# A change to a kernel

A Trainium2 kernel in raw Bass. Each change is traced through the code before it is run; then its result is given, and at the end why.

## The inputs

The reference program's inputs, by name, type and shape:

~~~text
L0_attn_x: float32 [8, 1024, 256]
L0_attn_ln_w: float32 [256]
L0_attn_ln_b: float32 [256]
L0_attn_Wq: float32 [256, 256]
L0_attn_bq: float32 [256]
L0_attn_Wk: float32 [256, 256]
L0_attn_bk: float32 [256]
L0_attn_Wv: float32 [256, 256]
L0_attn_bv: float32 [256]
L0_attn_Wo: float32 [256, 256]
L0_attn_bo: float32 [256]
L0_ffn_gate_w: float32 [256, 8]
L0_ffn_Wg: float32 [8, 256, 512]
L0_ffn_Wu: float32 [8, 256, 512]
L0_ffn_Wd: float32 [8, 512, 256]
~~~

## The kernel

This version passes the check below. Parts that the changes do not touch are left out, as marked.

~~~python
from contextlib import ExitStack
import concourse.bass as bass
import numpy as np
from concourse import mybir
ACT = mybir.ActivationFunctionType
ALU = mybir.AluOpType
AX_X = mybir.AxisListType.X
F32 = mybir.dt.float32
F32R = mybir.dt.float32r
BF16 = mybir.dt.bfloat16
U32 = mybir.dt.uint32
P = 128
LN_EPS = 1e-5
NHEAD = 16
NEXPERT = 8
DMA = 16
HPG = 4
KEYS_W = 32
NPART = 2
LANE = 64
LANES = P // LANE
NPAIR = HPG // LANES
RING = 3
PROBS = 3
KEPT = 3
SCORE_LIMIT = 78.0
VALUE_LIMIT = 20.0
class Tally:
    def __init__(self, sem, per):
        self.sem, self.per, self.base, self.count, self.limit = sem, per, 0, 0, per
    def start(self, n, spans=1):
        self.base, self.count, self.limit = n * self.per, 0, spans * self.per
    def mark(self, instruction):
        instruction.then_inc(self.sem, 1)
        self.count += 1
        assert self.count <= self.limit
# ... lines 37 to 39 left out
    def settle(self, eng, wait=None):
        if wait:
            wait(eng, self.sem, self.base + self.count)
        else:
            eng.wait_ge(self.sem, self.base + self.count)
    def end(self):
        assert self.count == self.limit, (self.count, self.limit)
def build(nc, x, ln_w, ln_b, wq_t, wk_t, wv_t, wo_t, bq, bk, bv, bo, gate_w, wg, wu, wd,
          cos, sin, ident, row0, heads, out):
    T, D = x.shape
    NB = 8
    S = T // NB
    TT = S // P
    DC = D // P
    HALF = S // 2
    HT = HALF // P
    HD = D // NHEAD
    HR = HD // 2
    NG = NHEAD // HPG
    KT = S // P
# ... lines 60 to 63 left out
    SCALE = float(HD) ** -0.5
    E = NEXPERT
    CAP = 2 * S // E
    BE = NB * E
    LISTS = 2 * BE
    F = wg.shape[2]
    FC = F // P
    q_dram = nc.dram_tensor("q_parts", (NB, NPART, 2, HR, NHEAD, S), F32).ap()
    k_dram = nc.dram_tensor("k_parts", (NB, NPART, 2, HR, NHEAD, S), F32).ap()
    shift_dram = nc.dram_tensor("shift_parts", (NB, NG, NPART, HPG * KT, P), F32).ap()
    o_dram = nc.dram_tensor("o_sums", (NB, 2, NG, HPG, 2, HD, HALF), F32).ap()
    rec_dram = nc.dram_tensor("den_recs", (NB, 2, NHEAD, HALF), F32).ap()
    xn_dram = nc.dram_tensor("xn_rows", (T, D), F32).ap()
    outer = ExitStack()
    with outer:
        def sem(name):
            return outer.enter_context(nc.semaphore(name))
        def keep(name, shape, dt):
            return outer.enter_context(nc.sbuf_tensor(name, shape, dt))
        ident_sb = keep("ident_sb", [P, P], F32)
        row0_sb = keep("row0_sb", [LISTS, 1], F32)
# ... lines 85 to 89 left out
def program(nc, ctx, g):
    (T, D, NB, S, TT, DC, HALF, HT, HD, HR, NG, KT, STEPS, ROWS, SHIFT, FULL, SCALE, E, CAP, BE, LISTS, F, FC) = (
        g[k] for k in "T D NB S TT DC HALF HT HD HR NG KT STEPS ROWS SHIFT FULL SCALE E CAP BE LISTS F FC".split())
# ... lines 93 to 96 left out
    UNITS = NB * HALVES // ST
# ... lines 98 to 100 left out
    x, out, q_dram, k_dram, shift_dram, o_dram, rec_dram, xn_dram = (
        g[k] for k in "x out q_dram k_dram shift_dram o_dram rec_dram xn_dram".split())
    ident_sb, row0_sb, affinity, top_gate, top_row = (
# ... lines 104 to 108 left out
    def sem(name):
        return ctx.enter_context(nc.semaphore(name))
    w_hi = [sb(f"w_hi{i}", [P, DC, D], F32R) for i in range(4)]
    w_lo = [sb(f"w_lo{i}", [P, DC, D], F32R) for i in range(4)]
    WQ, WK, WV, WO = range(4)
    cos_sb, sin_sb = sb("cos_sb", [P, S]), sb("sin_sb", [P, S])
    gate_sb = sb("gate_sb", [P, DC, KEYS_W])
    lnw_sb, lnb_sb = sb("lnw_sb", [P, DC]), sb("lnb_sb", [P, DC])
    bq_sb, bk_sb = sb("bq_sb", [P, 2]), sb("bk_sb", [P, 2])
    bv_sb, bo_sb = sb("bv_sb", [P, D]), sb("bo_sb", [P, D])
    minus_half = sb("minus_half", [P, HT])
    heads_sb, heads_bf = sb("heads_sb", [P, KEYS_W]), sb("heads_bf", [P, KEYS_W], BF16)
# ... lines 121 to 124 left out
    xin, xn, z = (sb(n, [P, HT, D]) for n in ("xin", "xn", "z"))
# ... lines 126 to 129 left out
    grown, offset = sb("grown", [P, KEPT, TT]), sb("offset", [P, KEPT, TT])
    xnT = sb("xnT", [P, DC, HALF])
    znT = sb("znT", [P, DC, HALF])
    zn_hi, zn_lo = sb("zn_hi", [P, DC, S], F32R), sb("zn_lo", [P, DC, S], F32R)
    lg_max, lg_sum, lg_rec = (sb(n, [P, HT]) for n in ("lg_max", "lg_sum", "lg_rec"))
    lg, lg_exp = sb("lg", [P, HT, E]), sb("lg_exp", [P, HT, E])
    qk = sb("qk", [P, 4, HALF])
    rot = sb("rot", [P, 4, HALF])
    square = [sb(f"square{i}", [P, HALF], BF16) for i in range(4)]
    parts = [sb(f"parts{i}", [P, NPART, 2, HALF], F32R) for i in range(2)]
    v_sb = sb("v_sb", [P, KT, D])
    q_stack = [sb(f"q_stack{i}", [P, NPAIR, S], F32R) for i in range(2)]
    k_stack = [sb(f"k_stack{i}", [P, NPAIR, S], F32R) for i in range(2)]
    v_ones = [sb(f"v_ones{i}", [P, KT, HPG, KEYS_W]) for i in range(2)]
# ... lines 144 to 148 left out
    num, rec = sb("num", [P, DC, HALF]), sb("rec", [P, DC, HALF])
# ... lines 150 to 186 left out
        sem(n) for n in ("row_cast", "row_added", "top_merged", "top_spread"))
    w_in, w_high, w_split = sem("w_in"), sem("w_high"), sem("w_split")
    rows_set = sem("rows_set")
    gathered = [sem(f"gathered{i}") for i in range(2)]
    scattered = [sem(f"scattered{i}") for i in range(UNITS)]
    xt_full, x_high, x_split = sem("xt_full"), sem("x_high"), sem("x_split")
# ... lines 193 to 199 stand in the diff
    stats1_done, stats2_done, rstd1_done, rstd2_done = (
# ... lines 201 to 209 stand in the diff
    stack_in = [sem(f"stack_in{i}") for i in range(2)]
    max_full, max_free, max_turned = sem("max_full"), sem("max_free"), sem("max_turned")
    shift_ready, shift_out, shift_in = sem("shift_ready"), sem("shift_out"), sem("shift_in")
# ... lines 213 to 219 left out
    dve_a = Tally(sem("dve_a"), 10)
    dve_b = Tally(sem("dve_b"), 2)
    dve_f = Tally(sem("dve_f"), 4)
    rotated, sq_ready, v_peaked, bound_ready = (sem(n) for n in ("rotated", "sq_ready", "v_peaked", "bound_ready"))
    dve_d = Tally(sem("dve_d"), 8)
    dve_t = Tally(sem("dve_t"), 3 * CAP // 8)
# ... lines 226 to 245 stand in the diff
    NFIRST, NNEXT = len(FIRST_JOBS), len(NEXT_JOBS) + len(PREV_JOBS)
    class Jobs:
        def __init__(self, base, by_cycle, order=None):
            self.base, self.by_cycle = base, by_cycle
            order = order or [by_cycle[c] for c in sorted(by_cycle)]
            self.offset = {job: i for i, job in enumerate(order)}
        def before(self, job):
            return self.base + self.offset[job]
        def done(self, job):
            return self.base + (self.offset[job] + 1)
        def drained(self, job):
# ... lines 257 to 269 stand in the diff
                    sum(by_act(other) == by_act(job) for other in FIRST_JOBS[:self.offset[job] + 1]))
    first_jobs = FirstJobs(0, None, FIRST_JOBS)
    NACT = sum(by_act(job) for job in FIRST_JOBS)
    last_jobs = jobs_of(NB - 1)
# ... lines 274 to 279 stand in the diff
    LOW_CYCLE = (28, 29, 30)
    END_BANKS = {("wo", q): (q // 2, q % 2) for q in range(QUARTERS)}
    ROUTER_CYCLE = (9, 19)
# ... lines 283 to 285 left out
    PARTS_DMA = 2 * DMA
    STACK_DMA = 4 * LANES * DMA
# ... lines 288 to 299 left out
    raw_weights = [probs[0][:, i, :].rearrange("p (c n) -> p c n", c=DC) for i in range(4)]
# ... lines 301 to 303 left out
    def hold(eng, s, value):
        need(eng, s, value)
        if not isinstance(value, int):
            eng.sem_inc(passed, 1)
# ... lines 308 to 311 left out
    def passes_on(eng, *counts):
        for s, n in counts:
            eng.sem_inc(s, n)
# ... lines 315 to 340 stand in the diff
                    sp.dma_start(q_stack[par][row:row + 2 * HD, :, cols].bitcast(F32),
                                 q_dram[b, :, :, :, heads, cols].rearrange("p a i h n -> (p a i) h n"))\
                      .then_inc(loaded, DMA)
                    sp.dma_start(q_stack[par][row + 2 * HD:row + 3 * HD, :, cols].bitcast(F32),
                                 q_dram[b, 0, :, :, heads, cols].rearrange("a i h n -> (a i) h n"))\
                      .then_inc(loaded, DMA)
                if 1 in which:
                    sp.dma_start(k_stack[par][row:row + HD, :, cols].bitcast(F32),
                                 k_dram[b, 0, :, :, heads, cols].rearrange("a i h n -> (a i) h n"))\
                      .then_inc(loaded, DMA)
                    sp.dma_start(k_stack[par][row + HD:row + 3 * HD, :, cols].bitcast(F32),
# ... lines 352 to 360 stand in the diff
                store_part(n, th, src)
        def shift_rows(b, hg, wide):
            u = b * NG + hg
            with sp.If(wide):
                hold(sp, shift_ready, u + 1)
# ... lines 366 to 374 left out
        def store_o(b, il):
            i = b * 2 * NG + il
            hold(sp, o_copied, i + 1)
            to, of = o_dram[b, il % 2, il // 2], o_sb[il % 2]
            sp.dma_start(to[:, 1, 0, :], of[HD:P:KEYS_W, :]).then_inc(o_out[il % 2], DMA)
            for j in range(HPG):
                sp.dma_start(to[j, 0, :, :], of[j * KEYS_W:j * KEYS_W + HD, :]).then_inc(o_out[il % 2], DMA)
# ... lines 382 to 395 left out
        def spread_rec(d, qh):
# ... lines 397 to 400 left out
            for c in range(DC):
                src = rec_dram[d, qh, c * HPC:(c + 1) * HPC].unsqueeze(1).to_broadcast([HPC, HD, HALF])
                sp.dma_start(rec[:, c, :], src).then_inc(sums_in, DMA)
# ... lines 404 to 411 left out
        def load_weights(e):
            for raw, dram in zip(w_raw, (wg, wu, wd)):
                sp.dma_start(raw, dram[e].rearrange("(c p) n -> p c n", p=P)).then_inc(w_in, DMA)
        def attend(b, nxt, prev):
# ... lines 416 to 436 left out
            else:
                sp.wait_ge(xn_out, 2 * DMA * NB)
                sp.wait_ge(side_free, jobs.base)
# ... lines 440 to 454 left out
            load_den(b, 0)
            load_num(b, 0)
            spread_rec(b, 0)
# ... lines 458 to 469 stand in the diff
        attend(NB - 1, None, NB - 2)
        store_o(NB - 1, 2 * NG - 1)
        load_den(NB - 1, 1)
# ... lines 473 to 479 left out
        for e in range(2, E):
            sp.wait_ge(w_split, WEIGHTS * e)
            load_weights(e)
# ... lines 483 to 494 stand in the diff
                           .rearrange("(t p) n -> p t n", p=P)).then_inc(x_in, DMA)
        def deviations(n, th):
            u = 2 * n + th
            pool_a.start(u)
            for stats_done, mv, ve, rstd, rstd_done in ((stats1_done, mv1, ve1, rstd1, rstd1_done),
                                                        (stats2_done, mv2, ve2, rstd2, rstd2_done)):
                hold(pool, stats_done, u + 1)
                pool_a.mark(pool.tensor_scalar(ve[:, :], mv[:, :, 1], LN_EPS, None, ALU.add))
                pool_a.settle(pool, hold)
                pool.tensor_tensor(rstd[:, :], ve[:, :], minus_half[:, :], ALU.pow).then_inc(rstd_done, 1)
            pool_a.end()
# ... lines 506 to 519 left out
        def gather(unit):
            e, bp, par = unit // UNITS, unit % UNITS, unit % 2
# ... lines 522 to 525 left out
            for t in range(ST):
                pool.indirect_dma_start(xs[par][:, t, :], None, xn_dram[:, :],
                                        bass.IndirectOffsetOnAxis(ap=rows_now[bp][:, t:t + 1], axis=0))\
                    .then_inc(gathered[par], DMA)
        def scatter(unit):
            e, bp, par = unit // UNITS, unit % UNITS, unit % 2
# ... lines 532 to 538 left out
        def attend(b, nxt, prev):
# ... lines 540 to 551 left out
            if nxt is not None:
                squares(nxt, 1)
                if nxt + 1 < NB:
# ... lines 555 to 566 stand in the diff
        for b in range(1, NB - 1):
            attend(b, b + 1, b - 1)
        attend(NB - 1, None, NB - 2)
        pool.wait_ge(xn_out, 2 * DMA * NB)
        pool.wait_ge(parts_ready, 2 * NB)
        pool.wait_ge(top_spread, 2)
        pool.wait_ge(side_free, last_jobs.done(("lists",)))
# ... lines 574 to 579 left out
        for bp in range(UNITS):
            pool.wait_ge(scattered[bp], ST * DMA * E)
    @block.scalar
    def _(act):
        def router(n, th):
            act.wait_ge(lg_ready, 2 * n + th + 1)
            act.activation(lg_exp[:, :, :], lg[:, :, :], ACT.Exp).then_inc(lg_exped, 1)
        def high_weights(e, m):
            act.wait_ge(w_in, WEIGHTS * DMA * (e + 1))
            act.copy(we_hi[e % 2][m], w_raw[m]).then_inc(w_high, 1)
        def turned(unit):
            for c in range(DC):
                act.wait_ge(xt_full, DC * unit + c + 1)
                act.copy(x_hi[:, c, :], xt_ps[c]).then_inc(x_high, 1)
        def high(unit, f):
            act.wait_ge(h_done, FC * unit + f + 1)
            act.copy(h_hi[:, f, :], h[f % 2]).then_inc(h_high, 1)
# ... lines 597 to 608 left out
        def attend(b, nxt, prev):
            for s in range(STEPS):
                at = b * STEPS + s
                need(act, pv_done, at - steps_since(s) + 1)
                for i in range(NPAIR):
                    p = NPAIR * s + i
                    act.wait_ge(qk_done, b * PAIRS + p + 1)
                    act.activation(probs[probs_of(s)][:, 2 * i:2 * i + 2, :], score[ring_of(p)][:, :, :], ACT.Exp,
                                   scale=SCALE).then_inc(exp_done, 1)
                for th in range(2):
                    if nxt is not None and s == 2 * ROUTER_CYCLE[th] + 1:
                        router(nxt, th)
                for m in range(WEIGHTS):
                    if nxt is None and s == 2 * WEIGHT_CYCLE[m] + 1:
# ... lines 623 to 663 stand in the diff
            attend(b, b + 1, b - 1)
        attend(NB - 1, None, NB - 2)
        act.wait_ge(parts_out, NB * 2 * PARTS_DMA)
# ... lines 667 to 671 left out
    def _(pe):
        def PASSES(w):
            return (w_hi[w], zn_hi), (w_lo[w], zn_hi), (w_hi[w], zn_lo)
        def turn_half(bank, n, src, ready, th, c):
            pe.wait_ge(ready, 2 * n + th + 1)
# ... lines 677 to 679 left out
        def logits(bank, jobs, th):
            pe.wait_ge(*jobs.drained(("x", th, DC - 1)))
# ... lines 682 to 686 left out
        def project(bank, n, th, k):
            w, a = ((WQ, 0), (WQ, 1), (WK, 0), (WK, 1))[k]
            pe.wait_ge(zn_ready, 2 * n + th + 1)
# ... lines 690 to 694 left out
        def project_v(bank, n, pair):
            pe.wait_ge(zn_ready, 2 * n + 2)
            for t2 in range(2):
                t = 2 * pair + t2
                for i, (wt, zt) in enumerate(PASSES(WV)):
                    for c in range(DC):
                        last = pe.matmul(bank[:, t2 * D:(t2 + 1) * D], zt[:, c, t * P:(t + 1) * P], wt[:, c, :],
                                         start=i == 0 and c == 0, stop=i == 2 and c == DC - 1)
# ... lines 703 to 709 stand in the diff
                for a in range(2):
                    last = pe.matmul(bank[s * KEYS_W:(s + 1) * KEYS_W, :], heads_bf[:, :], square[2 * s + a][:, :],
                                     start=a == 0, stop=a == 1)
            return last
        def turn_peaks(bank, n):
            pe.wait_ge(v_peaked, n + 1)
            if n == 0:
                pe.wait_ge(*first_jobs.drained(("square", 1)))
# ... lines 718 to 742 left out
        def run_job(jobs, job, n, d, bank):
            kind, args = job[0], job[1:]
            if kind in "xz":
                src, ready = (xn, xn_ready) if kind == "x" else (z, z_ready)
                if n == 0 and args[0] == 1:
                    src = late_xn if kind == "x" else late_z
# ... lines 749 to 765 left out
            last.then_inc(side_full, 1)
        def maxima(b, hg, at):
            u, n = b * NG + hg, HPG * KT
            par = hg % 2
# ... lines 770 to 780 left out
            pe.wait_ge(max_free, u * n + n)
            pe.transpose(score[0][0:n, 0, 0:P], row_max[:, :], ident_sb[:, :]).then_inc(max_turned, 1)
            pe.wait_ge(shift_in, (u + 1) * SHIFT_DMA)
# ... lines 784 to 789 stand in the diff
                for w in range(LANES):
                    rows = slice(w * LANE, w * LANE + FULL)
                    last = pe.matmul(score[ring_of(p)][:, w, :], k_stack[par][rows, i, kt * P:(kt + 1) * P],
                                     q_stack[par][rows, i, qh * HALF:(qh + 1) * HALF],
                                     start=True, stop=True)
                last.then_inc(qk_done, 1)
        def weigh(b, s):
            par, kt = (s // (2 * KT)) % 2, s % KT
            if kt == 0:
                need(pe, o_copied, b * 2 * NG + s // KT)
            if s % (2 * KT) == 0:
                pe.wait_ge(v_ones_ready, b * NG + (s // (2 * KT) + 1))
# ... lines 802 to 806 left out
        def attend(b, nxt, prev):
            wide = scores_wide(pe, b)
            jobs = jobs_of(b)
            for c in range(CYCLES):
                if c % KT == 0:
# ... lines 812 to 819 stand in the diff
                scores(b, 2 * c)
                for s in (2 * c - 2, 2 * c - 1):
                    if s >= 0:
                        weigh(b, s)
                    elif prev is not None:
                        weigh(prev, STEPS + s)
                scores(b, 2 * c + 1)
                if c in jobs.by_cycle:
                    job = jobs.by_cycle[c]
# ... lines 829 to 843 stand in the diff
        for b in range(1, NB - 1):
            attend(b, b + 1, b - 1)
        attend(NB - 1, None, NB - 2)
        def turn(unit):
            pe.wait_ge(gathered[unit % 2], ST * DMA * (unit // 2 + 1))
            for c in range(DC):
                need(pe, x_split, DC * unit + c - 1)
                if unit in (2, 3):
                    pe.wait_ge(side_free, end_jobs.done(("wo", 2 * (unit - 2) + c)))
# ... lines 853 to 888 left out
        for unit in range(E * UNITS):
# ... lines 890 to 894 left out
            if unit == 0:
                pe.wait_ge(o_copied, NB * 2 * NG)
                pe.wait_ge(side_free, end_jobs.base)
# ... lines 898 to 903 left out
    def _(dve):
        def stats_of(n, src, mv, done):
# ... lines 906 to 911 left out
            last.then_inc(done, 1)
        def scaled(to, src, mv, rstd, ready=None):
            for t in range(HT):
                last = dve.tensor_scalar(to[:, t, :], src[:, t, :], mv[:, t, 0:1], rstd[:, t:t + 1],
                                         ALU.subtract, ALU.mult)
            last.then_inc(ready, 1)
        def norm1(n, th):
            u = 2 * n + th
            dve_n.start(u)
# ... lines 921 to 928 stand in the diff
            dve.wait_ge(rstd1_done, u + 1)
            kept = (slice(None), n % KEPT, slice(th * HT, (th + 1) * HT))
            dve.tensor_scalar(grown[kept], rstd1[:, :], 1.0, None, ALU.add)
            dve.scalar_tensor_tensor(offset[kept], mv1[:, :, 0], -1.0, rstd1[:, :], ALU.mult, ALU.mult)
            if u > 1:
                dve.wait_ge(xn_out, DMA * u)
            to, of = (late_xn, late_x) if u == 1 else (xn, xin)
            scaled(to, of, mv1, rstd1, xn_ready)
            dve.wait_ge(xn_ready, u + 1)
            stats_of(n, to, mv2, stats2_done)
            dve_n.end()
        def norm3(n, th):
            dve.wait_ge(rstd2_done, 2 * n + th + 1)
            if n == 0 and th == 1:
                scaled(late_z, late_xn, mv2, rstd2, z_ready)
            else:
                scaled(z, xn, mv2, rstd2, z_ready)
        def turned_x(bank, th, c):
            dve.tensor_copy(xnT[:, c, :], bank[:, :]).then_inc(side_free, 1)
        def turned_z(bank, n, th, c, drained):
            if c == 0:
                need(dve, lg_ready, 2 * n + th)
            dve.tensor_scalar(znT[:, c, :], bank[:, :], lnw_sb[:, c:c + 1], lnb_sb[:, c:c + 1],
# ... lines 952 to 967 stand in the diff
            dve.transpose(turned, bank[:, 0:P]).then_inc(side_free, 1)
            dve.wait_ge(*jobs_drained(n, ("logits", th)))
            view = turned.rearrange("p (s e) -> p s e", e=KEYS_W)[:, :, 0:E]
            dve_a.mark(dve.tensor_reduce(lg_max[:, :], view, AX_X, ALU.max))
            dve_a.settle(dve)
            dve.tensor_tensor(lg[:, :, :], view, lg_max[:, :].unsqueeze(2).to_broadcast([P, HT, E]),
                              ALU.subtract).then_inc(lg_ready, 1)
# ... lines 975 to 985 left out
        def biased(bank, k):
            bias = (bq_sb, bk_sb)[k // 2]
            dve.tensor_scalar(qk[:, k, :], bank[:, :], bias[:, k % 2:k % 2 + 1], None, ALU.add)\
               .then_inc(side_free, 1)
        def products(jobs, th, s):
            cols = slice(th * HALF, (th + 1) * HALF)
            dve.wait_ge(*jobs.drained(("qk", th, 2 * s + 1)))
            a, b = qk[:, 2 * s, :], qk[:, 2 * s + 1, :]
# ... lines 994 to 999 stand in the diff
            last = dve.tensor_tensor(qk[:, 2 * s + 1, :], rot[:, 2, :], rot[:, 3, :], ALU.add)
            if s == 1:
                last.then_inc(rotated, 1)
            elif n == 0:
                last.then_inc(half_turned, 1)
            else:
                dve_a.mark(last)
        def norm_peaks(bank, th):
            dve.tensor_reduce(peaks[0:2 * KEYS_W, th:th + 1], bank[0:2 * KEYS_W, :], AX_X, ALU.max)\
               .then_inc(side_free, 1)
        def value_peak(jobs):
            dve.wait_ge(*jobs.drained(("v", KT // 2 - 1)))
            dve.tensor_reduce(peaks[:, 2:3], v_sb[:, :, :].rearrange("p t d -> p (t d)"), AX_X,
                              ALU.max, apply_absolute_value=True).then_inc(v_peaked, 1)
        def limits(bank, n):
# ... lines 1015 to 1018 left out
            dve.tensor_scalar(terms[:, KEYS_W + P:KEYS_W + 2 * P], bank[0:1, 3 * P:4 * P], -LIMIT / VALUE_LIMIT, None,
                              ALU.mult).then_inc(side_free, 1)
# ... lines 1021 to 1023 left out
            to = bound[:, n:n + 1] if isinstance(n, int) else bound[:, bass.ds(n, 1)]
# ... lines 1025 to 1030 left out
        def split(n, th, s):
            u = 2 * n + th
            if s == 0:
                dve.wait_ge(parts_out, u * PARTS_DMA)
                dve_a.settle(dve)
            else:
                dve.wait_ge(rotated, u + 1)
            to, of = parts[s], qk[:, 2 * s:2 * s + 2, :]
            dve_a.mark(dve.tensor_copy(to[:, 0, :, :], of))
            dve_a.settle(dve)
            last = dve.tensor_tensor(to[:, 1, :, :], of, to[:, 0, :, :], ALU.subtract)
            if s == 0:
                dve_a.mark(last)
            else:
# ... lines 1045 to 1051 stand in the diff
            if pair == 0:
                need(dve, v_ones_ready, NG * n)
            for t in range(2):
                last = dve.tensor_tensor(v_sb[:, 2 * pair + t, :], bank[:, t * D:(t + 1) * D], bv_sb[:, :], ALU.add)
            last.then_inc(side_free, 1)
# ... lines 1057 to 1059 left out
        def add_base(bank, d, quarter):
# ... lines 1061 to 1064 left out
            last.then_inc(side_free, 1)
        def affinities_in(bank):
            blocks = P // KEYS_W
            dve.tensor_copy(top_scores.rearrange("l (t s r) -> l t s r", t=blocks, s=HT),
                            bank[0:LISTS, :].rearrange("l (s t r) -> l t s r", s=HT, t=blocks)).then_inc(side_free, 1)
        def order_lists():
# ... lines 1071 to 1077 left out
            dve.tensor_scalar(row_f[own, :], row_f[own, :], row0_sb[own, :], None, ALU.add).then_inc(row_added, 1)
            dve.tensor_scalar(row_f[other, :], row_f[other, :], row0_sb[other, :], float(HALF), ALU.add, ALU.add)\
               .then_inc(row_added, 1)
        def merge_lists(bank):
# ... lines 1082 to 1087 left out
            dve.tensor_tensor(gates_all.rearrange("p e b h -> p h b e"),
                              first_wins.rearrange("p h (b e) -> p h b e", e=E),
                              gates_of[1].rearrange("p h (b e) -> p h b e", e=E), ALU.max).then_inc(top_spread, 1)
            dve.tensor_tensor(first_wins, first_wins, gates_of[1], ALU.is_ge)
            dve.tensor_tensor(first_rows, first_rows, rows_of[1], ALU.subtract).then_inc(top_merged, 1)
            dve.wait_ge(top_merged, 3)
            dve.tensor_tensor(first_rows, first_rows, first_wins, ALU.mult).then_inc(top_merged, 1)
# ... lines 1095 to 1110 left out
        def expert_unit(unit):
            e, bp, par = unit // UNITS, unit % UNITS, unit % 2
# ... lines 1113 to 1138 left out
        def take(jobs, job, n, d, bank):
            kind, args = job[0], job[1:]
            dve.wait_ge(side_full, jobs.done(job))
            if kind == "x":
                turned_x(bank, *args)
            elif kind == "z":
                turned_z(bank, n, *args, jobs.drained(job))
            elif kind == "logits":
                logits(bank, n, *args)
            elif kind == "qk":
                biased(bank, args[1])
            elif kind == "square":
                norm_peaks(bank, *args)
            elif kind == "v":
                values(bank, n, *args)
            elif kind == "peak":
                limits(bank, n)
            elif kind == "wo":
                add_base(bank, d, *args)
            elif kind == "lists":
                merge_lists(bank)
            else:
                affinities_in(bank)
# ... lines 1162 to 1169 left out
        def quarter_split(d, quarter):
            cols = slice(quarter % 2 * 2 * P, (quarter % 2 + 1) * 2 * P)
# ... lines 1172 to 1214 left out
        def attend(b, nxt, prev):
            wide = scores_wide(dve, b)
            jobs = jobs_of(b)
            for c in range(CYCLES):
                if c % KT == 0:
                    with dve.If(wide):
                        maxima(b, c // KT)
                    with dve.Else():
                        passes_on(dve, (max_free, HPG * KT), (dve_b.sem, dve_b.per), (shift_ready, 1))
# ... lines 1224 to 1265 left out
                if c in jobs.by_cycle:
                    take(jobs, jobs.by_cycle[c], nxt, prev, side[:, :])
                if nxt is None and c in LOW_CYCLE:
# ... lines 1269 to 1328 stand in the diff
        attend(NB - 1, None, NB - 2)
        copy_o(NB - 1, 2 * NG - 1)
        turned(0)
        for unit in range(E * UNITS):
            expert_unit(unit)
def kernel(**inputs):
# ... lines 1335 to 1338 left out
    NB, S, D = x.shape
    HD = D // NHEAD
# ... lines 1341 to 1361 left out
    args = {k: nc.dram_tensor(f"in_{k}", v.shape, mybir.dt.from_np(v.dtype), kind="ExternalInput").ap()
# ... lines 1363 to 1367 left out
~~~

## The check

Each version is built for the chip and then run in the instruction-level simulator with its race detector on. The run must end, and the outputs must be finite and agree with the reference within bounds. A version can fail by a data race, a semaphore race, a deadlock, NaN or inf, wrong values, a read of memory that it has not written, or a refusal by the build. The simulator fills memory that was never written with NaN and refuses most reads of bytes that still belong to an earlier tile.

## Change 1, to the kernel above

~~~diff
--- before.py
+++ after.py
@@ -193,7 +193,7 @@
     gate_full, up_full, silu_done, h_done, h_high, h_split = (
         sem(n) for n in ("gate_full", "up_full", "silu_done", "h_done", "h_high", "h_split"))
     down_full, y_scaled = sem("down_full"), sem("y_scaled")
-    const_in, weights_in = sem("const_in"), sem("weights_in")
+    const_in, table_in, weights_in = sem("const_in"), sem("table_in"), sem("weights_in")
     ones_set, zeros_set, heads_set, passed = sem("ones_set"), sem("zeros_set"), sem("heads_set"), sem("passed")
     const_set, weights_split, weights_high = sem("const_set"), sem("weights_split"), sem("weights_high")
     x_in, xn_out = sem("x_in"), sem("xn_out")
@@ -201,9 +201,12 @@
         sem(n) for n in ("stats1_done", "stats2_done", "rstd1_done", "rstd2_done"))
     xn_ready, z_ready = sem("xn_ready"), sem("z_ready")
     side_full, side_free, act_free = sem("side_full"), sem("side_free"), sem("act_free")
-    square_set, gate_cleared, lg_ready = sem("square_set"), sem("gate_cleared"), sem("lg_ready")
+    gate_cleared, lg_ready = sem("gate_cleared"), sem("lg_ready")
     zn_high, parts_high, half_turned = sem("zn_high"), sem("parts_high"), sem("half_turned")
     late_x_in, q_ready, early_in = sem("late_x_in"), sem("q_ready"), sem("early_in")
+    late_in = [sem(n) for n in ("late_q_in", "late_k_in")]
+    part_out = [sem(n) for n in ("q_part_out", "k_part_out")]
+    qk_copied, first_x_in = sem("qk_copied"), sem("first_x_in")
     zn_ready, lg_exped, aff_done = sem("zn_ready"), sem("lg_exped"), sem("aff_done")
     parts_ready, parts_out = sem("parts_ready"), sem("parts_out")
     v_ones_ready = sem("v_ones_ready")
@@ -226,20 +229,21 @@
     pool_a = Tally(sem("pool_a"), 2)
     HPC = P // HD
     QUARTERS = S // (2 * P)
-    CONSTS = 13
+    CONSTS, TABLES = 9, 4
     CYCLES, PAIRS = STEPS // 2, STEPS * NPAIR
     GROUP_PAIRS = PAIRS // NG
     EXTRA_STEP = 51
     assert EXTRA_STEP % 3 == 0 and (STEPS - 1 - EXTRA_STEP) % 3 == 0 and (PAIRS - 2) % RING == 0
     FIRST_JOBS = (("x", 0, 0), ("x", 0, 1), ("z", 0, 0), ("z", 0, 1), ("logits", 0), ("qk", 0, 0), ("qk", 0, 1),
-                  ("x", 1, 0), ("x", 1, 1), ("z", 1, 0), ("z", 1, 1), ("qk", 0, 2), ("qk", 0, 3), ("logits", 1),
-                  ("square", 0), ("v", 0), ("v", 1), ("v", 2), ("v", 3),
-                  ("qk", 1, 0), ("qk", 1, 1), ("qk", 1, 2), ("qk", 1, 3), ("square", 1), ("peak",))
+                  ("x", 1, 0), ("x", 1, 1), ("z", 1, 0), ("z", 1, 1), ("qk", 0, 2), ("qk", 0, 3), ("qk", 1, 2),
+                  ("square", 0), ("qk", 1, 3), ("qk", 1, 0), ("qk", 1, 1), ("v", 0), ("v", 1), ("v", 2), ("v", 3),
+                  ("square", 1), ("logits", 1), ("peak",))
     NEXT_JOBS = {2: ("x", 0, 0), 3: ("x", 0, 1), 4: ("z", 0, 0), 5: ("z", 0, 1), 6: ("logits", 0),
                  7: ("qk", 0, 0), 8: ("qk", 0, 1), 10: ("qk", 0, 2), 11: ("x", 1, 0), 12: ("qk", 0, 3),
                  13: ("x", 1, 1), 14: ("z", 1, 0), 16: ("z", 1, 1), 17: ("logits", 1), 18: ("square", 0),
                  19: ("qk", 1, 0), 20: ("qk", 1, 1), 21: ("qk", 1, 2), 22: ("qk", 1, 3),
                  24: ("v", 0), 25: ("v", 1), 26: ("v", 2), 27: ("v", 3), 28: ("square", 1), 29: ("peak",)}
+    SECOND_JOBS = {c + (c < 9): job for c, job in NEXT_JOBS.items()}
     PREV_JOBS = {9: ("wo", 0), 15: ("wo", 1), 23: ("wo", 2), 30: ("wo", 3)}
     LAST_JOBS = {0: ("top",), 9: ("wo", 0), 15: ("wo", 1), 23: ("wo", 2), 27: ("lists",), 30: ("wo", 3)}
     END_JOBS = (("wo", 0), ("wo", 1), ("wo", 2), ("wo", 3))
@@ -257,13 +261,13 @@
             return side_free, self.done(job)
     def jobs_of(b):
         if isinstance(b, int) and b == 0:
-            return Jobs(NFIRST, NEXT_JOBS)
+            return Jobs(NFIRST, SECOND_JOBS)
         base = b * NNEXT + (NFIRST + len(NEXT_JOBS) - NNEXT)
         if isinstance(b, int) and b == NB - 1:
             return Jobs(base, LAST_JOBS)
         return Jobs(base, {**NEXT_JOBS, **PREV_JOBS})
     def by_act(job):
-        return job[0] in ("x", "qk")
+        return job[0] in ("x", "z", "qk")
     class FirstJobs(Jobs):
         def drained(self, job):
             return ((side_free, act_free)[by_act(job)],
@@ -274,6 +278,8 @@
     end_jobs = Jobs(last_jobs.base + len(LAST_JOBS), None, END_JOBS)
     def jobs_drained(n, job):
         return (first_jobs if n == 0 else jobs_of(n - 1)).drained(job)
+    def first_raw(th, k):
+        return qk[:, k, :] if th == 0 else (rec, num)[k // 2][:, k % 2, :]
     FIRST_BANKS = tuple(score[i][:, w, :] for i in range(RING) for w in range(2)) + (o_ps[:, :], side[:, :])
     WEIGHT_CYCLE = (20, 21, 22)
     LISTS_CYCLE = 25
@@ -315,26 +321,28 @@
     block = ctx.enter_context(nc.Block())
     @block.sync
     def _(sp):
-        consts = ((ident_sb[:, :], g["ident"]), (row0_sb[0:BE, :], g["row0"]), (row0_sb[BE:LISTS, :], g["row0"]),
-                  (cos_sb[:, :], g["cos"]), (sin_sb[:, :], g["sin"]),
-                  (heads_sb[:, :], g["heads"]),
+        consts = ((ident_sb[:, :], g["ident"]),
                   (lnw_sb[:, :], g["ln_w"]),
                   (lnb_sb[:, :], g["ln_b"]),
+                  (gate_sb[:, :, 0:E], g["gate_w"].rearrange("(c p) e -> p c e", p=P)),
                   (bq_sb[:, :], g["bq"]),
                   (bk_sb[:, :], g["bk"]),
+                  (heads_sb[:, :], g["heads"]),
+                  (row0_sb[0:BE, :], g["row0"]), (row0_sb[BE:LISTS, :], g["row0"]))
+        tables = ((cos_sb[:, :], g["cos"]), (sin_sb[:, :], g["sin"]),
                   (bv_sb[:, :], g["bv"].partition_broadcast(P)),
-                  (bo_sb[:, :], g["bo"].partition_broadcast(P)),
-                  (gate_sb[:, :, 0:E], g["gate_w"].rearrange("(c p) e -> p c e", p=P)))
-        assert len(consts) == CONSTS
-        for i, name in enumerate(("wq_t", "wk_t", "wv_t", "wo_t")):
-            sp.dma_start(raw_weights[i], g[name].rearrange("(c p) n -> p c n", p=P)).then_inc(weights_in, DMA)
+                  (bo_sb[:, :], g["bo"].partition_broadcast(P)))
+        assert len(consts) == CONSTS and len(tables) == TABLES
+        sp.dma_start(xin[:, :, :], x[0:HALF, :].rearrange("(t p) n -> p t n", p=P)).then_inc(first_x_in, DMA)
         sp.wait_ge(gate_cleared, 1)
         for to, of in consts:
             sp.dma_start(to, of).then_inc(const_in, DMA)
+        for to, of in tables:
+            sp.dma_start(to, of).then_inc(table_in, DMA)
         def load_stack(b, hg, th=None, which=(0, 1)):
             par = hg % 2
             cols = slice(0, S) if th is None else slice(th * HALF, (th + 1) * HALF)
-            loaded = early_in if th == 0 else stack_in[par]
+            loaded = stack_in[par] if th is None else early_in if th == 0 else late_in[which[0]]
             for w in range(LANES):
                 heads, row = slice(hg * HPG + w, (hg + 1) * HPG, LANES), w * LANE
                 if 0 in which:
@@ -352,9 +360,9 @@
                                  k_dram[b, :, :, :, heads, cols].rearrange("p a i h n -> (p a i) h n"))\
                       .then_inc(loaded, DMA)
         def store_part(n, th, src):
-            dram = (q_dram, k_dram)[src]
+            dram, landed = (q_dram, k_dram)[src], part_out[src] if n == 0 else parts_out
             sp.dma_start(dram[n, :, :, :, :, th * HALF:(th + 1) * HALF].rearrange("p a i h n -> (i h) (p a) n"),
-                         parts[src][:, :, :, :].bitcast(F32).rearrange("k p a n -> k (p a) n")).then_inc(parts_out, DMA)
+                         parts[src][:, :, :, :].bitcast(F32).rearrange("k p a n -> k (p a) n")).then_inc(landed, DMA)
         def store_parts(n, th):
             hold(sp, parts_ready, 2 * n + th + 1)
             for src in range(2):
@@ -458,12 +466,18 @@
             if prev is not None:
                 store_y(prev, 1, jobs)
         sp.wait_ge(ones_set, 4)
-        for th in range(2):
-            for src, ready in enumerate((q_ready, parts_ready)):
-                sp.wait_ge(ready, th + 1)
-                store_part(0, th, src)
-                sp.wait_ge(parts_out, th * PARTS_DMA + (src + 1) * DMA)
-                load_stack(0, 0, th, (src,))
+        for src, ready in enumerate((q_ready, parts_ready)):
+            sp.wait_ge(ready, 1)
+            store_part(0, 0, src)
+        for src in range(2):
+            sp.wait_ge(part_out[src], DMA)
+            load_stack(0, 0, 0, (src,))
+        for src, ready in ((1, parts_ready), (0, q_ready)):
+            sp.wait_ge(ready, 2)
+            store_part(0, 1, src)
+            sp.wait_ge(part_out[src], 2 * DMA)
+            load_stack(0, 0, 1, (src,))
+        passes_on(sp, (parts_out, 2 * PARTS_DMA))
         attend(0, 1, None)
         for b in range(1, NB - 1):
             attend(b, b + 1, b - 1)
@@ -483,12 +497,10 @@
         hold(sp, y_out, 2 * DMA * NB)
     @block.gpsimd
     def _(pool):
-        pool.dma_start(xin[:, :, :], x[0:HALF, :].rearrange("(t p) n -> p t n", p=P)).then_inc(x_in, DMA)
+        pool.memset(gate_sb[:, :, :], 0.0).then_inc(gate_cleared, 1)
         pool.dma_start(late_x, x[HALF:S, :].rearrange("(t p) n -> p t n", p=P)).then_inc(late_x_in, DMA)
-        pool.memset(gate_sb[:, :, :], 0.0).then_inc(gate_cleared, 1)
         pool.memset(minus_half[:, :], -0.5).then_inc(const_set, 1)
-        for i in range(2):
-            pool.memset(v_ones[i][:, :, :, :], 1.0).then_inc(const_set, 1)
+        pool.memset(k_stack[1][:, :, :].bitcast(F32), 1.0).then_inc(ones_set, 1)
         def load_x(n, th):
             hold(pool, xn_ready, 2 * n + th)
             pool.dma_start(xin[:, :, :], x[bass.ds(n * S + th * HALF, HALF), :]
@@ -555,12 +567,16 @@
                     load_x(nxt + 1, 0)
                 hold(pool, side_free, jobs_of(b).done(("v", KT // 2 - 1)))
                 set_v(nxt, 0)
-        hold(pool, const_set, 3)
+        hold(pool, const_set, 1)
         deviations(0, 0)
+        deviations(0, 1)
         store_xn(0, 0)
-        deviations(0, 1)
+        pool.memset(q_stack[1][:, :, :].bitcast(F32), 0.0).then_inc(ones_set, 1)
+        for i in range(2):
+            pool.memset(v_ones[i][:, :, :, :], 1.0).then_inc(const_set, 1)
         store_xn(0, 1)
         load_x(1, 0)
+        hold(pool, const_set, 3)
         hold(pool, *first_jobs.drained(("v", KT // 2 - 1)))
         set_v(0, 0)
         attend(0, 1, None)
@@ -623,41 +639,50 @@
                         act.wait_ge(side_free, last_jobs.base)
                         high_weights(0, m)
         def first_high(th, s):
-            if th == 1 and s == 0:
-                act.wait_ge(parts_out, PARTS_DMA)
+            if th == 1:
+                act.wait_ge(part_out[s], DMA)
             act.wait_ge((half_turned, rotated)[s], th + 1)
             act.copy(parts[s][:, 0, :, :], qk[:, 2 * s:2 * s + 2, :]).then_inc(parts_high, 1)
+        def first_turned(bank, job):
+            kind, th, c = job
+            if kind == "x":
+                act.copy(xnT[:, c, :], bank).then_inc(act_free, 1)
+            else:
+                if th == 1 and c == 0:
+                    router(0, 0)
+                act.activation(znT[:, c, :], bank, ACT.Identity, bias=lnb_sb[:, c:c + 1], scale=lnw_sb[:, c:c + 1])\
+                   .then_inc(act_free, 1)
+                if c == DC - 1:
+                    act.wait_ge(*first_jobs.drained(job))
+                    act.copy(zn_hi[:, :, th * HALF:(th + 1) * HALF], znT[:, :, :]).then_inc(zn_high, 1)
+        def first_qk(bank, th, k):
+            bias = (bq_sb, bk_sb)[k // 2][:, k % 2:k % 2 + 1]
+            act.activation(first_raw(th, k), bank, ACT.Identity, bias=bias).then_inc(qk_copied, 1)
+            if (th, k) == (1, 2):
+                act.wait_ge(side_full, first_jobs.done(("square", 0)))
+            act.activation(square[k][:, :], bank, ACT.Square, bias=bias).then_inc(act_free, 1)
+        for i, name in enumerate(("wq_t", "wk_t", "wv_t", "wo_t")):
+            act.dma_start(raw_weights[i], g[name].rearrange("(c p) n -> p c n", p=P)).then_inc(weights_in, DMA)
         act.wait_ge(weights_in, 4 * DMA)
         for i in range(4):
             act.copy(w_hi[i][:, :, :], raw_weights[i]).then_inc(weights_high, 1)
         act.wait_ge(const_in, CONSTS * DMA)
         for job in FIRST_JOBS:
+            if not by_act(job):
+                continue
             bank = FIRST_BANKS[first_jobs.offset[job] % len(FIRST_BANKS)]
-            if by_act(job):
-                act.wait_ge(side_full, first_jobs.done(job))
-            if job[0] == "x":
-                act.copy(xnT[:, job[2], :], bank).then_inc(act_free, 1)
-            elif job[0] == "z" and job[2] == DC - 1:
-                cols = slice(job[1] * HALF, (job[1] + 1) * HALF)
-                act.wait_ge(*first_jobs.drained(job))
-                act.copy(zn_hi[:, :, cols], znT[:, :, :]).then_inc(zn_high, 1)
-            elif job[0] == "qk":
-                k, bias = job[2], (bq_sb, bk_sb)[job[2] // 2][:, job[2] % 2:job[2] % 2 + 1]
-                if job[1] == 1 and k == 0:
-                    act.wait_ge(parts_ready, 1)
-                    act.wait_ge(side_full, first_jobs.done(("square", 0)))
-                act.activation(square[k][:, :], bank, ACT.Square, bias=bias).then_inc(square_set, 1)
-                act.activation(qk[:, k, :], bank, ACT.Identity, bias=bias).then_inc(act_free, 1)
-                if job == ("qk", 0, 3):
-                    first_high(0, 0)
-            elif job == ("square", 0):
+            act.wait_ge(side_full, first_jobs.done(job))
+            if job[0] == "qk":
+                first_qk(bank, *job[1:])
+            else:
+                first_turned(bank, job)
+            if job == ("z", 1, DC - 1):
+                first_high(0, 0)
+            elif job == ("qk", 1, 3):
                 first_high(0, 1)
-            elif job == ("square", 1):
-                first_high(1, 0)
-                first_high(1, 1)
-            elif job[0] == "logits":
-                router(0, job[1])
-        act.wait_ge(weights_split, 1)
+        first_high(1, 1)
+        router(0, 1)
+        act.wait_ge(weights_split, 2)
         act.wait_ge(xn_out, 2 * DMA)
         attend(0, 1, None)
         for b in range(1, NB - 1):
@@ -703,7 +728,7 @@
             return last
         def head_norms(bank, n, th):
             if n == 0:
-                pe.wait_ge(square_set, 4 * th + 4)
+                pe.wait_ge(*first_jobs.drained(("qk", th, (3, 1)[th])))
             else:
                 pe.wait_ge(sq_ready, 2 * (n - 1) + th + 1)
             for s in range(2):
@@ -784,6 +809,10 @@
         def scores(b, s):
             hg, qh, kt = s // (2 * KT), (s // KT) % 2, s % KT
             par = hg % 2
+            if b == 0 and s == KT // 2:
+                pe.wait_ge(late_in[1], STACK_DMA // 2)
+            elif b == 0 and s == KT:
+                pe.wait_ge(late_in[0], STACK_DMA // 2)
             for i in range(NPAIR):
                 p = NPAIR * s + i
                 need(pe, exp_done, b * PAIRS + (p - pairs_since(p) + 1))
@@ -812,8 +841,12 @@
                     hg = c // KT
                     if b == 0 and hg == 0:
                         pe.wait_ge(early_in, STACK_DMA)
-                    pe.wait_ge(stack_in[hg % 2], (b * (NG // 2) + hg // 2 + 1) * STACK_DMA)
+                    else:
+                        pe.wait_ge(stack_in[hg % 2], (b * (NG // 2) + hg // 2 + hg % 2) * STACK_DMA)
                     with pe.If(wide):
+                        if b == 0 and hg == 0:
+                            pe.wait_ge(late_in[1], STACK_DMA // 2)
+                            pe.wait_ge(late_in[0], STACK_DMA // 2)
                         maxima(b, hg, b * STEPS + 2 * c)
                     with pe.Else():
                         passes_on(pe, (max_full, HPG * KT), (max_turned, 1))
@@ -829,15 +862,16 @@
                     pe.wait_ge(side_free, jobs.before(job))
                     run_job(jobs, job, nxt, prev, side[:, :])
         pe.wait_ge(const_in, CONSTS * DMA)
-        pe.wait_ge(const_set, 3)
-        pe.wait_ge(ones_set, 4)
-        pe.wait_ge(heads_set, 1)
         pe.wait_ge(zeros_set, 2)
         for k, job in enumerate(FIRST_JOBS):
             if k >= len(FIRST_BANKS):
                 pe.wait_ge(*first_jobs.drained(FIRST_JOBS[k - len(FIRST_BANKS)]))
             if job == ("qk", 0, 0):
                 pe.wait_ge(weights_split, 1)
+            elif job == ("v", 0):
+                pe.wait_ge(weights_split, 2)
+            elif job == ("square", 0):
+                pe.wait_ge(heads_set, 1)
             run_job(first_jobs, job, 0, None, FIRST_BANKS[k % len(FIRST_BANKS)])
         pe.wait_ge(side_free, NFIRST)
         attend(0, 1, None)
@@ -921,8 +955,10 @@
             if u == 1:
                 dve.wait_ge(late_x_in, DMA)
                 dve.wait_ge(stats2_done, 1)
+            elif u == 0:
+                dve.wait_ge(first_x_in, DMA)
             else:
-                dve.wait_ge(x_in, DMA * max(u, 1))
+                dve.wait_ge(x_in, DMA * (u - 1))
             stats_of(n, late_x if u == 1 else xin, mv1, stats1_done)
         def norm2(n, th):
             u = 2 * n + th
@@ -952,16 +988,15 @@
                               ALU.mult, ALU.add).then_inc(side_free, 1)
             if c == DC - 1:
                 cols = slice(th * HALF, (th + 1) * HALF)
-                if n > 0:
-                    dve_a.start(2 * n + th)
-                if n == 0:
-                    dve.wait_ge(zn_high, th + 1)
-                else:
-                    dve.wait_ge(*drained)
-                    dve_a.mark(dve.tensor_copy(zn_hi[:, :, cols], znT[:, :, :]))
-                    dve_a.settle(dve)
-                dve.tensor_tensor(zn_lo[:, :, cols], znT[:, :, :], zn_hi[:, :, cols], ALU.subtract)\
-                   .then_inc(zn_ready, 1)
+                dve_a.start(2 * n + th)
+                dve.wait_ge(*drained)
+                dve_a.mark(dve.tensor_copy(zn_hi[:, :, cols], znT[:, :, :]))
+                dve_a.settle(dve)
+                low_z(th)
+        def low_z(th):
+            cols = slice(th * HALF, (th + 1) * HALF)
+            dve.tensor_tensor(zn_lo[:, :, cols], znT[:, :, :], zn_hi[:, :, cols], ALU.subtract)\
+               .then_inc(zn_ready, 1)
         def logits(bank, n, th):
             dve.wait_ge(zn_ready, 2 * n + th + 1)
             turned = znT[:, 0, 0:P]
@@ -994,6 +1029,16 @@
             for i, (v, tab) in enumerate(((a, cos_sb), (b, sin_sb), (a, sin_sb), (b, cos_sb))):
                 last = dve.tensor_tensor(rot[:, i, :], v, tab[:, cols], ALU.mult)
             dve_a.mark(last)
+        def first_products(th, s):
+            cols = slice(th * HALF, (th + 1) * HALF)
+            copied = {(0, 0): 0, (0, 1): 2, (1, 1): 4, (1, 0): 6}[th, s]
+            a, b = first_raw(th, 2 * s), first_raw(th, 2 * s + 1)
+            dve.wait_ge(qk_copied, copied + 1)
+            dve.tensor_tensor(rot[:, 0, :], a, cos_sb[:, cols], ALU.mult)
+            dve.tensor_tensor(rot[:, 2, :], a, sin_sb[:, cols], ALU.mult)
+            dve.wait_ge(qk_copied, copied + 2)
+            dve.tensor_tensor(rot[:, 1, :], b, sin_sb[:, cols], ALU.mult)
+            dve_a.mark(dve.tensor_tensor(rot[:, 3, :], b, cos_sb[:, cols], ALU.mult))
         def rotary(s, n=None):
             dve_a.settle(dve)
             dve.tensor_tensor(qk[:, 2 * s, :], rot[:, 0, :], rot[:, 1, :], ALU.subtract)
@@ -1045,7 +1090,13 @@
                 last.then_inc(parts_ready, 1)
                 dve_a.end()
         def first_low(th, s):
-            dve.wait_ge(parts_high, 2 * th + s + 1)
+            if (th, s) == (1, 0):
+                dve.wait_ge(part_out[0], DMA)
+                dve.wait_ge(half_turned, 2)
+                dve_a.mark(dve.tensor_copy(parts[0][:, 0, :, :], qk[:, 0:2, :]))
+                dve_a.settle(dve)
+            else:
+                dve.wait_ge(parts_high, 2 * th + s + 1)
             dve.tensor_tensor(parts[s][:, 1, :, :], qk[:, 2 * s:2 * s + 2, :], parts[s][:, 0, :, :], ALU.subtract)\
                .then_inc((q_ready, parts_ready)[s], 1)
         def values(bank, n, pair):
@@ -1269,60 +1320,68 @@
                     if c == LOW_CYCLE[0]:
                         dve.wait_ge(parts_out, NB * 2 * PARTS_DMA)
                     low_weights(0, LOW_CYCLE.index(c))
-        for i in range(2):
-            dve.memset(k_stack[i][:, :, :].bitcast(F32), 1.0).then_inc(ones_set, 1)
-            dve.memset(q_stack[i][:, :, :].bitcast(F32), 0.0).then_inc(ones_set, 1)
         dve.memset(peaks[:, :], 0.0).then_inc(zeros_set, 1)
         dve.memset(terms[:, :], 0.0).then_inc(zeros_set, 1)
+        dve.memset(k_stack[0][:, :, :].bitcast(F32), 1.0).then_inc(ones_set, 1)
+        dve.memset(q_stack[0][:, :, :].bitcast(F32), 0.0).then_inc(ones_set, 1)
+        def first(*job):
+            take(first_jobs, job, 0, None, FIRST_BANKS[first_jobs.offset[job] % len(FIRST_BANKS)])
+        def first_weights(pair):
+            dve.wait_ge(weights_high, 2 * pair + 2)
+            for i in range(2 * pair, 2 * pair + 2):
+                last = dve.tensor_tensor(w_lo[i][:, :, :], raw_weights[i], w_hi[i][:, :, :], ALU.subtract)
+            last.then_inc(weights_split, 1)
+        def first_low_z(th):
+            dve.wait_ge(zn_high, th + 1)
+            low_z(th)
         norm1(0, 0)
         norm2(0, 0)
         norm1(0, 1)
+        norm3(0, 0)
+        first_weights(0)
+        norm2(0, 1)
+        dve.wait_ge(zeros_set, 2)
+        dve_a.start(0, 2)
+        first_low_z(0)
+        first_weights(1)
+        norm3(0, 1)
         dve.wait_ge(const_in, CONSTS * DMA)
         dve.tensor_copy(heads_bf[:, :], heads_sb[:, :]).then_inc(heads_set, 1)
-        dve.wait_ge(zeros_set, 2)
-        dve_a.start(0, 2)
-        norm3(0, 0)
-        dve.wait_ge(weights_high, 4)
-        for i in range(4):
-            last = dve.tensor_tensor(w_lo[i][:, :, :], raw_weights[i], w_hi[i][:, :, :], ALU.subtract)
-        last.then_inc(weights_split, 1)
-        def first(*job):
-            take(first_jobs, job, 0, None, FIRST_BANKS[first_jobs.offset[job] % len(FIRST_BANKS)])
-        first("z", 0, 0)
-        first("z", 0, 1)
-        norm2(0, 1)
         first("logits", 0)
-        norm3(0, 1)
-        first("z", 1, 0)
-        first("z", 1, 1)
-        products(first_jobs, 0, 0)
+        dve.wait_ge(table_in, TABLES * DMA)
+        first_products(0, 0)
         rotary(0, 0)
         affinities(0, 0)
-        first("logits", 1)
+        first_low_z(1)
+        first_low(0, 0)
         dve.wait_ge(half_turned, 1)
-        products(first_jobs, 0, 1)
-        first_low(0, 0)
+        first_products(0, 1)
         rotary(1, 0)
         first("square", 0)
+        dve.wait_ge(rotated, 1)
+        first_products(1, 1)
+        first_low(0, 1)
+        dve.wait_ge(parts_ready, 1)
+        rotary(1, 0)
         first("v", 0)
-        first_low(0, 1)
-        for pair in range(1, KT // 2):
-            first("v", pair)
-        products(first_jobs, 1, 0)
+        first("v", 1)
+        first_low(1, 1)
+        first("v", 2)
+        first("v", 3)
+        value_peak(first_jobs)
+        first("square", 1)
+        first("logits", 1)
+        first("peak")
+        dve.wait_ge(act_free, NACT)
+        passes_on(dve, (side_free, NACT))
+        dve.wait_ge(rotated, 2)
+        first_products(1, 0)
+        dve.wait_ge(q_ready, 1)
         rotary(0, 0)
-        dve.wait_ge(half_turned, 2)
-        products(first_jobs, 1, 1)
         first_low(1, 0)
-        rotary(1, 0)
-        value_peak(first_jobs)
-        first_low(1, 1)
         affinities(0, 1)
-        first("square", 1)
-        first("peak")
         dve_a.skip(dve, 2 * dve_a.per - dve_a.count)
         dve_a.end()
-        dve.wait_ge(act_free, NACT)
-        passes_on(dve, (side_free, NACT))
         attend(0, 1, None)
         for b in range(1, NB - 1):
             attend(b, b + 1, b - 1)
~~~

### Trace

1. The diff, hunk by hunk.
 - Semaphores: adds `table_in`, `late_in[2]`, `part_out[2]`, `qk_copied`, `first_x_in`; drops `square_set`.
 - Constants: 9 consts plus 4 tables. `FIRST_JOBS` is reordered, `SECOND_JOBS` is new, and `by_act` now takes `z`.
 - `first_raw`: the th=1 raw q/k go to `rec` and `num`.
 - sync: first x load, split constants, new store/load order for `parts` and the stacks.
 - gpsimd: memsets moved, `deviations(0, 1)` moved before `store_xn(0, 0)`.
 - scalar: weight DMAs, `first_turned`, `first_qk`, three `first_high` calls.
 - tensor: `late_in` waits, fewer start waits, `weights_split` 1 and 2.
 - vector: `first_products`, `first_low`, `low_z`, a new prologue order.

2. Job counts. The new `FIRST_JOBS` has x 4, z 4, logits 2, qk 8, square 2, v 4, peak 1 = 25. `NACT` = 4 + 4 + 8 = 16. The vector engine frees logits0, square0, v0..v3, square1, logits1, peak = 9 on `side_free`, in list order, and `passes_on(dve, (side_free, NACT))` brings it to 25 = `NFIRST`. This closes.

3. `x_in`. The first load now signals `first_x_in`, and the late half keeps `late_x_in`. `load_x(1, 0)` is therefore the first on `x_in`, and `DMA * (u - 1)` at u=2 is 16. It agrees.

4. Statistics buffers. Can `deviations(0, 1)` overwrite `rstd1` before `norm2(0, 0)` has read it? It holds `stats1_done` 2, which comes from `norm1(0, 1)`, after `norm2(0, 0)` on the vector queue. For `rstd2` it holds `stats2_done` 2 from `norm2(0, 1)`, after `norm3(0, 0)`. The Trainium skill's page on PSUM calls the VectorE queue strict FIFO. Both are ordered.

5. `znT`. `logits` transposes into `znT[:, 0, 0:P]`, and the scalar engine then writes z(1,0) there. `first_turned` calls `router(0, 0)` first, which waits `lg_ready` 1, and that is raised by the last read of the transposed view. `first_low_z(0)` precedes it on the vector queue. `xnT` at x(1,0) is guarded by `side_full` 8, past logits0 at 5. Closed.

6. Bank ring on the tensor engine. Job 8 waits for job 0, job 12 (qk 0,3) for logits0, job 14 (square0) for qk(0,1), and job 18 (v0) for z(1,1). All are earlier on their draining engine. Square0 also needs qk(0,3), and the scalar engine reaches that before qk(1,2), where it waits `side_full` for square0. There is no cycle. `heads_set` comes from a vector copy before `logits0`.

7. `qk_copied`. The scalar order is (0,0),(0,1),(0,2),(0,3),(1,2),(1,3),(1,0),(1,1), giving 1..8. The table `{(0,0):0, (0,1):2, (1,1):4, (1,0):6}` matches it. Whether `rec` or `num` shares space with another prologue buffer rests on lines left out; their printed allocation is separate.

8. Weights. `first_weights(0)` waits `weights_high` 2 and `first_weights(1)` waits 4, each raising `weights_split` by one. Tensor waits 1 before qk, which uses WQ and WK, and 2 before v0. Scalar waits 2 before `attend` reuses `probs[0]`. Closed.

9. The high parts. Each `first_high` ends with
 `act.copy(parts[s][:, 0, :, :], ...).then_inc(parts_high, 1)`.
 The scalar prologue now calls it after z(1, DC-1) as (0,0), after qk(1,3) as (0,1), and once after the loop as (1,1). The (1,0) call was removed. Hence `parts_high` takes the values 1, 2, 3.

10. Is the missing increment supplied by the vector engine? `first_low` for (1,0) does `dve_a.mark(dve.tensor_copy(parts[0][:, 0, :, :], qk[:, 0:2, :]))`. `Tally.mark` attaches `then_inc(self.sem, 1)`, so that copy raises the `dve_a` semaphore and not `parts_high`. Its following subtraction raises `q_ready`.

11. What do the consumers wait for? In the other branch: `dve.wait_ge(parts_high, 2 * th + s + 1)`. First call (0,0): 1, met. Second (0,1): 2, met. Third, `first_low(1, 1)`: 2·1 + 1 + 1 = 4. The old code made four `first_high` calls, so 4 was its exact total. The new code has three, so 4 is unreachable.

12. Could an unseen line raise `parts_high`? Every printed increment is in `first_high`. The passing code's waits 1..4 equalled its four calls, so a further increment in an untouched line would have let those waits pass a copy early. Nothing printed adds one.

13. Does the run get as far as `first_low(1, 1)`? On the vector queue, `affinities(0, 0)` needs `lg_exped` 1 from `router(0, 0)`, available after `logits0`. `first_low(0, 0)` needs `first_high(0, 0)`, which needs `half_turned` 1 from `rotary(0, 0)`, already issued. `first_products(1, 1)` needs qk(1,3), available after square0. `first_low(0, 1)` raises `parts_ready` 1, after which `rotary(1, 0)` sets `rotated` 2. The values v0 and v1 follow. Then comes `first_low(1, 1)`, asking for 4. Scalar reaches `first_high(1, 1)`: it waits `part_out[1]` DMA, for which sync stores after `parts_ready` 1, and `rotated` 2. That lifts `parts_high` to 3, and no further increment follows.

14. What stays blocked. Vector stops before v2, v3, `value_peak`, square1, logits1 and peak. Scalar waits in `router(0, 1)` for `lg_ready` 2. Sync waits for `parts_ready` 2. Gpsimd waits for the drain of v3. Tensor fills banks and then waits in `turn_peaks` for `v_peaked` 1, raised by `value_peak`, which the vector engine never reaches.

15. Remaining places, briefly. `dve_a` has a limit of 20; the added mark is for (1,0) and the z marks are not used at n=0, so `skip` covers the rest, `affinities` marks being left out. `parts[1]` reuse is guarded by `part_out[1]`. `qk[2:4]` reuse in `rotary(1, 0)` waits `parts_ready` 1, after `parts_high` 2, so the scalar read is over. `late_in[0]` and `late_in[1]` each take half of `STACK_DMA`, matching the tensor waits. `ones_set` still totals 4 from two engines, and sync waits for all of them.

16. Weighing. The prologue up to `first_low(1, 1)` shows no unordered access in the printed lines. The stop there is certain on every schedule, because the wait demands 4 and only three increments exist. The forecast is a hang in the prologue, before any output is written.

Verdict before the run: it deadlocks (chance of passing: 3 in 100).

### Result

The version deadlocked.

~~~text
DeadlockException: Deadlock detected!
simulate(): machine quiescent with 18 timeline(s) still parked — deadlock:
  core 0 I-1515: parked on SemWait { wait: SyncWait { sync_type: semaphore, id: 144, ant_name: Some("side_free"), wait_mode: sem_ge_imm, wait_value: Some(6), wait_reg: None }, receive_overhead_ns: 35 }
  core 0 I-21817: parked on SemWait { wait: SyncWait { sync_type: semaphore, id: 149, ant_name: Some("parts_high"), wait_mode: sem_ge_imm, wait_value: Some(4), wait_reg: None }, receive_overhead_ns: 7 }
[cut]
~~~

## Trying a fix

Steps 9 to 11 found it: I-21817 is the vector engine's wait for `parts_high` 4, in a prologue that raises three. I-1515, `side_free` 6, is the drain of v3 from step 14. The message is cut. The wait must count three copies.

~~~diff
--- before.py
+++ after.py
@@ -1097,5 +1097,5 @@
                 dve_a.settle(dve)
             else:
-                dve.wait_ge(parts_high, 2 * th + s + 1)
+                dve.wait_ge(parts_high, th + s + 1)
             dve.tensor_tensor(parts[s][:, 1, :, :], qk[:, 2 * s:2 * s + 2, :], parts[s][:, 0, :, :], ALU.subtract)\
                .then_inc((q_ready, parts_ready)[s], 1)
~~~

The calls (0,0), (0,1) and (1,1) now ask for 1, 2 and 3, exactly the increments the scalar engine makes, each after its own copy. Each later increment follows the earlier wait through `rotated`, so no semaphore race arises. The run now reaches `first_low(1, 0)` and the shifted `SECOND_JOBS`. Their fit with left-out vector lines, and the space behind `rec` and `num`, are the remaining risks; both seem moderate. Chance of passing: 84 in 100.

The patched version passed the check.

The pass shows that the count reaches three, as the deadlock showed that it does not reach four, and that nothing behind the stop fails this check; the patched version was not run on a chip. The patch cures the fault: each wait again asks for the copy that its subtraction reads. It adds no order and gives up no overlap or part of the change. The forecast's concern over left-out vector lines and the space of `rec` and `num` did not show.

## Why change 1 failed

The rule comes from the code: a `wait_ge` for more than the total of all increments never ends. Before the change the same wait was met, because four `first_high` calls raised the count in the order in which `first_low` asked for it. A chip would be harmed too (not run): the Trainium skill's page on debugging hangs names unsatisfiable semaphore waits as a cause of hangs.

The trace in hindsight. Steps 9 to 11 decided it, and they hold. Step 12 inferred that no left-out line raises `parts_high`; the parked wait shows that none raised it to 4. Step 13 said that `affinities(0, 0)` needs `lg_exped` 1; the lines of that call are left out, so this could not be checked, and the run did get past the call. Step 7's doubt about `rec` and `num`, and step 15's `dve_a` total, rested on lines not printed; the patched version, which keeps both, passed the check.

To carry over. When a change moves one of several counted copies to another engine under a different semaphore, recount every wait on the old semaphore against the increments that remain, in the order in which they are made.
